# A change to a kernel

A Trainium2 kernel in raw Bass. Each change is traced through the code before it is run; then its result is given, and at the end why.

## The inputs

From the reference program:

~~~python
kernel_name = 'mk_gnn_resnorm_d4_gnn_r16_a645b5'
~~~

The reference program's inputs, by name, type and shape:

~~~text
x: float32 [3125, 64]
src: int32 [100000]
dst: int32 [100000]
edge_attr_4: float32 [100000, 4]
edge_type_9: int32 [100000]
node_vec: float32 [3125]
L0_gnn_Wq: float32 [64, 64]
L0_gnn_bq: float32 [64]
L0_gnn_Wk: float32 [64, 64]
L0_gnn_bk: float32 [64]
L0_gnn_Wv: float32 [64, 64]
L0_gnn_bv: float32 [64]
L0_gnn_Wo: float32 [64, 64]
L0_gnn_bo: float32 [64]
L0_gnn_Wf: float32 [64, 64]
L0_gnn_bf: float32 [64]
L0_gnn_gamma: float32 [64]
L0_gnn_beta: float32 [64]
L1_gnn_W: float32 [64, 64]
L1_gnn_We: float32 [3, 64]
L1_gnn_be: float32 [64]
L1_gnn_Wpre: float32 [192, 64]
L1_gnn_bpre: float32 [64]
L1_gnn_Wpost: float32 [832, 64]
L1_gnn_bpost: float32 [64]
L1_gnn_Wih: float32 [64, 192]
L1_gnn_bih: float32 [192]
L1_gnn_Whh: float32 [64, 192]
L1_gnn_bhh: float32 [192]
L2_gnn_W1a: float32 [64, 128]
L2_gnn_b1a: float32 [128]
L2_gnn_W1b: float32 [128, 128]
L2_gnn_b1b: float32 [128]
L2_gnn_W2a: float32 [128, 128]
L2_gnn_b2a: float32 [128]
L2_gnn_W2b: float32 [128, 128]
L2_gnn_b2b: float32 [128]
L2_gnn_Wlin: float32 [128, 64]
L2_gnn_blin: float32 [64]
L3_gnn_weights: float32 [3, 18, 64, 64]
L3_gnn_biases: float32 [3, 18, 64]
~~~

## The kernel

This version passes the check below. Parts that the changes do not touch are left out, as marked.

~~~python
from contextlib import ExitStack, nullcontext
import concourse.bass as bass
from concourse import mybir
F32 = mybir.dt.float32
BF16 = mybir.dt.bfloat16
I32 = mybir.dt.int32
I16 = mybir.dt.int16
U8 = mybir.dt.uint8
ALU = mybir.AluOpType
ACT = mybir.ActivationFunctionType
X_AXIS = mybir.AxisListType.X
P = 128
N, E, C, R = 3125, 100000, 64, 9
# ... lines 14 to 17 left out
SLOTS = 16
# ... lines 19 to 31 left out
EPS = 1e-5
KV = 2 * C + 3
LREC = 8 * SLOTS
GBUF = SLOTS * KV
OWN = 3 * C + 3
GROUPS = [list(range(g, min(g + 4, NB))) for g in range(0, NB, 4)]
BIASED = 7
PAIRS = [list(range(g, min(g + 2, NB))) for g in range(0, NB, 2)]
def build(nc, a, out):
    dram = lambda name, shape, dt=F32: nc.dram_tensor(name, shape, dt, kind="Internal").ap()
    rec_tab = dram("rec_tab", [E + WSLOTS, REC], I32)
    dst_tab = dram("dst_tab", [E], I32)
    ptr_tab = dram("ptr_tab", [NP])
    sorted_dst = dram("sorted_dst", [E, 1], I32)
    sorted_rec = dram("sorted_rec", [E, REC], I32)
    tmin_tab = dram("tmin_tab", [NROW], I16)
    step_tab = dram("step_tab", [STEPS], I16)
    kv_tab = dram("kv_tab", [NP, KV])
    at_tab = dram("at_tab", [NB, P, NP], BF16)
    at_pack = dram("at_pack", [NB, P, GW], I32)
    own_tab = dram("own_tab", [NP, OWN])
    b_tab = dram("b_tab", [NP, C])
    lin_tab = [dram(f"lin_tab{u}", [STEPS // 2, P, LREC]) for u in range(2)]
    x2_tab = dram("x2_tab", [NP, C])
    h1_tab = dram("h1_tab", [NP, 2 * C])
    cnt_tab = dram("cnt_tab", [NP, R])
    with ExitStack() as ctx:
        sb = lambda name, shape, dt=F32: ctx.enter_context(nc.sbuf_tensor(name, shape, dt))
        sem = lambda name: ctx.enter_context(nc.semaphore(name))
        arena = sb("arena", [P, 26600])
        def at(off, parts, *shape, dt=F32):
            n = 1
            for s in shape:
                n *= s
            v = arena[0:parts, off:off + n]
            if dt != F32:
                v = v.bitcast(dt)
            if len(shape) == 2:
                v = v.rearrange("p (a b) -> p a b", b=shape[1])
            if len(shape) == 3:
                v = v.rearrange("p (a b c) -> p a b c", b=shape[1], c=shape[2])
            return v
        rec_sb = at(0, EP, EW, REC, dt=I32)
        attr_sb = at(7500, EP, EW, 4)
        dst_sb = at(12500, EP, EW, dt=I32)
        src_sb = at(13750, EP, EW, dt=I32)
        typ_sb = at(15000, EP, EW, dt=I32)
        ownN = at(7500, P, NB, OWN)
        binned = at(16250, P, NB, BINS)
        at_least = at(22575, P, NB, BINS + 1)
        pairsN = at(24300, P, NB, NB)
        dstrow = at(19450, P, NB, ROW, dt=I32)
        junk_dve = at(22575, P, NP)
        earlier = at(25150, P, NB, NB)
        junk16 = at(22575, P, NP, dt=BF16).rearrange("p (k n) -> p k n", k=2)
        tminB = at(25775, P, NROW // 2, dt=I16)
        ind3 = at(16250, P, SP_, NB)
        indw = at(23450, P, SP_, NB)
        G = [at(0, P, SLOTS, KV), at(GBUF, P, SLOTS, KV)]
        G1 = [at(0, P, SLOTS, C), at(GBUF, P, SLOTS, C)]
        G3 = [at(0, P, SLOTS, 2 * C), at(GBUF, P, SLOTS, 2 * C)]
        prod = at(2 * GBUF, P, SLOTS, 2 * C)
        weighted = [at(6208, P, SLOTS, C + HEADS), at(21754, P, SLOTS, C + HEADS)]
        ownR = at(7296, P, NB, 3 * C)
        accV = at(12100, P, NB, C + HEADS)
        onehotA = at(19450, P, 4 * GW // 2, dt=BF16).rearrange("p (s c) -> p s c", s=4)
        onehot = at(13800, P, 4 * GW, dt=BF16).rearrange("p (r s c) -> p r s c", r=2, s=4)
        colI = at(18408, P, GW // 2, dt=I16)
        atS = at(16000, P, GW, dt=I32)
        packed = at(16600, P, GW)
        place = at(26190, P, NB, len(DIGITS))
        hsrc = at(19450, ROW, NROW, dt=I32)
        accMx = at(14100, P, NB, C)
        accMn = at(15700, P, NB, C)
        accS = at(17300, P, NB, 2 * C)
        accS1, accS2 = accS[:, :, 0:C], accS[:, :, C:]
        hh = [at(4160 + 4240 * u, P, SLOTS, C) for u in range(2)]
        hsq = [at(5184 + 4240 * u, P, C, SLOTS) for u in range(2)]
        hmax = [at(6352 + 4240 * u, P, C, SLOTS) for u in range(2)]
        hmin = [at(7376 + 4240 * u, P, C, SLOTS) for u in range(2)]
        aR = at(20500, P, NB, C)
        mpR = at(22100, P, NB, C)
        sR = at(23700, P, NB, C)
        early_aggT = [at(1024, P, 8 * P), at(3104, P, 8 * P)]
        late_aggT = [at(12640, P, 9 * P), at(20500, P, 9 * P)]
        gates_rz = [at(6400, P, 8, 2 * C), at(5184, P, 8, 2 * C), at(14100, P, 9, 2 * C)]
        gates_n = [at(25300, P, 8, 2 * C), at(4160, P, 8, 2 * C), at(15252, P, 9, 2 * C)]
        square_of = at(12640, P, 9, C)
        scrC = at(21100, P, 9, C)
        atL = [at(NP // 2 * k, P, NP // 2, dt=BF16) for k in range(5)]
        h1R = at(8000, P, NB, 2 * C)
        acc3 = at(11200, P, NB, 2 * C)
        hT = at(14400, P, NP)
        parts2 = at(11200, P, NB * 3 * C // 2, dt=BF16).rearrange("p (b k c) -> p b k c", b=NB, k=3)
        parts3 = at(17600, P, NB * 3 * C, dt=BF16).rearrange("p (b k c) -> p b k c", b=NB, k=3)
        cntR = at(22400, P, NB, 2, R)
        relb = at(15552, P, NB, C)
        cntT = at(22850, BIASED * 2 * R, 4 * P)
        sumL3 = at(23700, P, NB, C)
        rest3 = at(25300, P, 4, 2 * C)
        scr3 = at(25812, P, 4, C)
        T1 = sb("T1", [P, NP])
        T2 = sb("T2", [P, NP])
        agg = T1[:, 0:9 * 4 * C].rearrange("p (b k c) -> p b k c", b=9, k=4)
        unread_squares = T1[:, 0:9 * C].rearrange("p (b c) -> p b c", c=C)
        prodL3 = [at(14400, P, 2 * R * C), T1[:, 13 * P:13 * P + 2 * R * C]]
        acc2 = T2[:, 1024:1024 + NB * C].rearrange("p (b c) -> p b c", c=C)
        ring2 = lambda k, gi, n: T2[:, 1024 * k + GW * (gi % 2):1024 * k + GW * (gi % 2) + P * n]
        xN = sb("xN", [P, NB, C])
        x1R = sb("x1R", [P, NB, C])
        stepW = sb("step_word", [1, STEPS], I16)
        stage = T2[:, 0:NSTAGE * 4 * C].rearrange("p (s b c) -> p s b c", s=NSTAGE, b=2)
        accT = sb("accT", [P, NB, R])
        histo = sb("histo", [P, NB * R])
        rec = [sb(f"rec{u}", [P, SLOTS, REC], I32) for u in range(2)]
        wide = sb("rec_window", [P, WSLOTS, REC], I32)
        win = [sb(f"win{u}", [P, 1], I32) for u in range(2)]
        slotOK = sb("slotOK", [P, NB, SLOTS])
        nitB = sb("nitB", [P, NB])
        digit = [sb(f"digit{u}", [P, SLOTS])[:] for u in range(2)]
        code_in = [sb(f"code_in{u}", [P, SLOTS])[:] for u in range(2)]
        negdigit = [sb(f"negdigit{u}", [P, 4])[:] for u in range(2)]
        negcode = [sb(f"negcode{u}", [P, 4])[:] for u in range(2)]
        codes = sb("codes", [P, NB, 3])
        identB = sb("identB", [P, P], BF16)
        masks = [sb(f"mask{u}", [P, SLOTS])[:] for u in range(2)]
        lin = [sb(f"lin{u}", [P, 8, SLOTS]) for u in range(2)]
        row_of = [lin[u][:, 0].bitcast(I32) for u in range(2)]
        ewm, relation, neg, pos = ([lin[u][:, k] for u in range(2)] for k in (1, 2, 3, 4))
        eam = [lin[u][:, 5:8].rearrange("p k s -> p (k s)").rearrange("p (s k) -> p s k", k=3) for u in range(2)]
        eaT = [sb(f"eaT{u}", [3 * SLOTS, P])[:] for u in range(2)]
        Wshared = sb("Wshared", [P, 2 * R * C])
        Wslots = Wshared[0:3 * SLOTS, 0:SLOTS * C].rearrange("p (s c) -> p s c", c=C)
        Wsixths = Wshared[:].rearrange("p (j n r) -> p j n r", n=C, r=6)
        WeR = sb("WeR", [C, SLOTS, 3])
        score = [sb(f"score{u}", [P, SLOTS, HEADS]) for u in range(2)]
        expd = [sb(f"expd{u}", [P, SLOTS, HEADS]) for u in range(2)]
        red = sb("red", [P, 4 * C])
        rel_hot = sb("rel_hot", [P, SLOTS, R])
        rel_sum = sb("rel_sum", [P, R])
        relF = sb("relF", [P, R])
        oh_lo = sb("oh_lo", [ROW, 2, P, 8], BF16)
        hots = lambda v: v[0:ROW].bitcast(BF16).rearrange("p (c j) -> p c j", j=8)
        oh_hi = [hots(arena[:, o:o + 900]) for o in (1120, 25400)]
        lane_of = hots(arena[:, 12768:12768 + 512])
        code_of = hots(arena[:, 3140:3140 + 900])
        part = at(24000, ROW, NROW)
        code = at(24800, ROW, NROW)
        partB = sb("hist_part", [ROW, NROW], BF16)[:]
        codeB = sb("hist_code", [ROW, NROW], BF16)[:]
        htyp = at(22650, ROW, NROW, dt=I32)
        zerosb = sb("zerosb", [P, GW], BF16)
        edge_sums = sb("edge_sums", [P, 3, NB])
        ident = sb("ident", [P, P])
        nodeI = sb("nodeI", [P, NB], I32)
        nodeF = sb("nodeF", [P, NB])
        slotI = sb("slotI", [P, SLOTS], I32)
        slotF = sb("slotF", [P, SLOTS])
        relI = sb("relI", [P, R], I32)
        laneI = sb("laneI", [P, P], I16)
        codeI = sb("codeI", [P, NB * R], I16)
        gI = sb("gI", [P, SP_], I32)
        gF = sb("gF", [P, SP_])
        triU = sb("triU", [P, P])
        binI = sb("binI", [P, BINS + 1], I32)
        binF = sb("binF", [P, BINS + 1])
        reach = sb("reach", [P, BINS + 1])
# ... lines 199 to 246 left out
        tp = ctx.enter_context(nc.psum_tensor("tp", [P, 2, 512], F32))
# ... lines 248 to 261 left out
        tp_full, tp_evac = sem("tp_full"), sem("tp_evac")
# ... lines 263 to 297 left out
        attrsT_full, attrsT_ready, edge_terms = (sem(n) for n in ("attrsT_full", "attrsT_ready", "edge_terms"))
# ... lines 299 to 330 left out
        TAIL = 4
# ... lines 332 to 387 left out
        S = lambda k: small[:, k, :]
# ... lines 389 to 394 left out
        def _(sp):
# ... lines 396 to 467 left out
            pairs = sp.value_load(totI[0:1, 0:1], min_val=HI + TAIL, max_val=STEPS // 2 - 8)
# ... lines 469 to 487 left out
            pairs = sp.value_load(totI[0:1, 0:1], min_val=HI + TAIL, max_val=STEPS // 2 - 8)
# ... lines 489 to 523 left out
        def _(pool):
# ... lines 525 to 601 left out
            def gather_loop(L, buf, table):
                pairs = pool.value_load(totI[0:1, 0:1], min_val=HI + TAIL, max_val=STEPS // 2 - 8)
# ... lines 604 to 629 left out
            pairs = pool.value_load(totI[0:1, 0:1], min_val=HI + TAIL, max_val=STEPS // 2 - 8)
# ... lines 631 to 686 left out
        def _(pe):
# ... lines 688 to 762 left out
                for c in range(GW // P):
                    last = pe.transpose(tp[:, 0, c * P:(c + 1) * P], packed[:, c * P:(c + 1) * P], ident[:])
                last.then_inc(at_full, 1)
            pe.wait_ge(tp_evac, ring["tp"])
            pe.wait_ge(mm_evac, ring["mm"])
            pe.wait_ge(steps_in, 16)
            pe.wait_ge(oh_ready, 1)
            pe.wait_ge(hist_oh, 1)
            pe.matmul(hist[:, 0:NB * R], zerosb[:, 0:P], zerosb[:, 0:NB * R], start=True, stop=True)
            clear_counts()
            def count_types(g, u):
                pe.wait_ge(hist_oh, g + 2)
                for j in range(8):
                    last = pe.matmul(hist[:, 0:NB * R], oh_lo[:, u, :, j], oh_hi[u][:, :, j],
                                     start=False, stop=True, skip_group_check=True)
                last.then_inc(hist_mm, 1)
            pe.drain().then_inc(at_full, 1)
            pairs = pe.value_load(totI[0:1, 0:1], min_val=HI + TAIL, max_val=STEPS // 2 - 8)
            def step0(i, u):
                if True:
                    word = pe.value_load(stepW[0:1, bass.ds(2 * i + u, 1)], min_val=0, max_val=WMAX)
                    new = word & 32
                    pe.wait_ge(ohA_ready, 2 * i + u + 1)
                    count_slots(onehotA).then_inc(ohA_summed, 1)
                    with pe.If(new > 0):
                        pe.wait_ge(a_copied, finished(word))
                        clear_counts()
                    for q in range(3):
                        pe.wait_ge(oh_ready, 6 * i + 3 * u + q + 2)
                        count_slots(onehot[:, (u + q) % 2]).then_inc(oh_summed, 1)
                    with pe.If(new > 0):
                        transpose_counts(finished(word))
            def attended(g, copied):
                pe.wait_ge(tp_evac, copied)
                product_group([(P, (C * j, C * (j + 1)), [(T1[0:C + 1, sum_cols(b)], Wo[:])])
                               for j, b in enumerate(g)])
            def transpose_front(g):
                k = ring["tp"]
                pe.wait_ge(tp_evac, k)
                for j, b in enumerate(g):
                    last = pe.transpose(tp[0:C, 1, j * P:(j + 1) * P], sR[:, b], ident[:])
                last.then_inc(tp_full, 1)
                ring["tp"] = k + 1
            front = front_pairs(pe)
            with aligned(pe, 0, front) as i:
                for u in range(2):
                    step0(i, u)
            for t in range(2 * TAIL):
                step0(front + t // 2, t % 2)
                if t == 0:
                    pe.wait_ge(sums_done, WV)
                    for g in HALVES[0]:
                        transpose_front(g)
                    attended(GROUPS[0], ring["tp"])
                    attended(GROUPS[1], ring["tp"])
                if t == 2:
                    attended(GROUPS[2], ring["tp"])
            pe.wait_ge(ohA_ready, 2 * pairs + 1)
            count_slots(onehotA).then_inc(ohA_summed, 1)
            transpose_counts(NB)
            pe.wait_ge(at_ready, NB + 1)
            pe.wait_ge(sums_done, WV + 1)
            pe.wait_ge(tp_evac, ring["tp"])
            for gi, g in enumerate(HALVES[1]):
                transpose_group([sR[:, b] for b in g])
                if gi == 1:
                    pe.wait_ge(ones_back, 1)
                if gi:
                    attended(HALVES[1][gi - 1], ring["tp"] - 1)
            attended(HALVES[1][-1], ring["tp"])
            pe.wait_ge(mm_evac, ring["mm"])
            a_and_root = Wabm[:].rearrange("k (t c) -> k t c", c=C)[:, 0:3:2]
            for half, done, parts in zip(HALVES, (X1A, X1), (B_PARTS[0:2], B_PARTS[2:])):
                pe.wait_ge(x_done, done)
                for g in half:
                    transpose_group([x1R[:, b] for b in g])
                pe.wait_ge(tp_evac, ring["tp"])
                for part in parts:
                    product_group([(P, (C * j, C * (j + 1)), [(T2[0:C + 1, cols(b)], Wabm[:, C:2 * C])])
                                   for j, b in enumerate(part)])
# ... lines 843 to 864 stand in the diff
            pe.wait_ge(edges_counted, 1)
            pe.matmul(l3[:, 2, 0:1], ones[:], totF[:, 0:1], start=True, stop=True).then_inc(edges_known, 1)
            front = front_pairs(pe)
            with pe.Fori(HI, front) as i:
                for u in range(2):
                    step1(i, u, False)
            def sums_in(c, b, h):
                return agg[:, b - CHUNKS[c][0][0], 2 * h:2 * h + 2].rearrange("p a c -> p (a c)")
            def transpose_into(bank, aps):
                for j, ap in enumerate(aps):
                    last = pe.transpose(bank[0:ap.shape[1], j * P:(j + 1) * P], ap, ident[:])
                last.then_inc(tp_full, 1)
                ring["tp"] += 1
            def early_transposes(c):
                pe.wait_ge(sums_done, AGG[c])
                pe.wait_ge(mm_evac, MM_AGG[c])
                for h in range(2):
                    if h:
                        pe.wait_ge(act_r, SPREAD + c + 1)
                    for k, g in enumerate(CHUNKS[c]):
                        transpose_into(early_banks[2 * h + k], [sums_in(c, b, h) for b in g])
            def early_mix(c):
                pe.wait_ge(tp_evac, ring["tp"])
                lo = CHUNKS[c][0][0]
                for k, g in enumerate(CHUNKS[c]):
                    for j, b in enumerate(g):
                        for h in range(2):
                            last = pe.matmul(early_banks[k][:, P * j:P * (j + 1)], early_aggT[h][:, cols(b - lo)],
                                             Wagg[:, h].rearrange("p a c -> p (a c)"), start=(h == 0), stop=(h == 1))
# ... lines 894 to 900 stand in the diff
                    early_mix(0)
                if t == 5:
                    early_transposes(1)
                if t == 6:
                    early_mix(1)
                    pe.wait_ge(sums_done, OUT[0])
                    for k, g in enumerate(CHUNKS[0]):
                        transpose_into(early_banks[2 + k], [sR[:, b] for b in g])
            outs = [ring["tp"]]
            def transpose_sums(c):
                pe.wait_ge(sums_done, AGG[c])
                for h in range(2):
                    if h:
                        pe.wait_ge(act_r, SPREAD + c + 1)
                    for g in CHUNKS[c]:
                        transpose_group([sums_in(c, b, h) for b in g])
            def mix_sums(c, copied):
                pe.wait_ge(tp_evac, copied)
                lo = CHUNKS[c][0][0]
                for g in CHUNKS[c]:
                    product_group([(P, (P * j, P * (j + 1)),
                                    [(late_aggT[h][:, cols(b - lo)], Wagg[:, h].rearrange("p a c -> p (a c)"))
                                     for h in range(2)])
                                   for j, b in enumerate(g)])
            def transpose_out(c):
                pe.wait_ge(sums_done, OUT[c])
                for g in CHUNKS[c]:
                    transpose_group([sR[:, b] for b in g])
            def gate_products(c, copied):
                pe.wait_ge(tp_evac, copied)
                for k in range(GATED[c], GATED[c + 1]):
                    if k >= 4:
                        pe.wait_ge(gate_used, k - 3)
                    bank = gate_banks[k % 4]
                    for j, b in enumerate(PAIRS[k]):
                        pe.matmul(bank[:, 4 * C * j:4 * C * (j + 1)], onesB[:], gate_bias[:], start=True, stop=False)
                        last = pe.matmul(bank[:, 4 * C * j:4 * C * (j + 1)], T2[:, cols(b)], Wgate[:],
                                         start=False, stop=True)
                    last.then_inc(gate_full, 1)
            transpose_out(1)
            outs.append(ring["tp"])
            gate_products(0, outs[0])
            gate_products(1, outs[1])
            transpose_sums(2)
            mix_sums(2, ring["tp"])
            transpose_out(2)
            gate_products(2, ring["tp"])
            pe.wait_ge(gate_used, len(PAIRS))
            def conv_begin(c, b):
                n = NB * c + b
                depth = len(conv_banks[c])
                pe.wait_ge(at_in[n % 5], 16 * (n // 5 + 1))
                if n >= 4:
                    pe.wait_ge(conv_evac, NB * c + b - depth + 1)
            def conv_terms(c, b, lo, hi):
                parts = parts3 if c else parts2
                w = parts.shape[2] * parts.shape[3]
                n = NB * c + b
                for t in range(lo, hi):
                    last = pe.matmul(conv_banks[c][b % len(conv_banks[c])][:, 0:w], atL[n % 5][:, cols(t)],
                                     parts[:, t].rearrange("p k c -> p (k c)"), start=(t == 0), stop=(t == NB - 1))
                if hi == NB:
                    last.then_inc(conv_full, 1)
            span = lambda g: slice(g[0] * P, (g[-1] + 1) * P)
            zT, hTs = {}, {}
            def first_z(gi):
                pe.wait_ge(z_done, gi + 1)
                transpose_group([sR[:, b] for b in GROUPS[gi]])
                zT[gi] = ring["tp"]
            def first_a(gi):
                pe.wait_ge(tp_evac, zT[gi])
                product_group([(P, (0, P * len(GROUPS[gi])), [(W1a[:], T1[0:C, span(GROUPS[gi])])])])
            def first_b(gi):
                pe.wait_ge(mm_evac, MM_MLP[0] + 2 * gi + 1)
                n = len(GROUPS[gi])
                product_group([(P, (0, P * n), [(W1b[:], ring2(0, gi, n))])])
            def first_h(gi):
                pe.wait_ge(mm_evac, MM_MLP[0] + 2 * gi + 2)
                transpose_group([hT[:, cols(b)] for b in GROUPS[gi]])
            def second_z(gi):
# ... lines 981 to 1153 left out
        def _(act):
            row = lambda v: v.rearrange("(a n) -> a n", a=1)
            ring = {"tp": 0, "mm": 0, "q": 0}
            def copy_transposed(dst, n, width):
                k = ring["tp"]
                act.wait_ge(tp_full, k + 1)
                act.activation(dst, tp[0:width, k % 2, 0:n], ACT.Copy).then_inc(tp_evac, 1)
# ... lines 1161 to 1204 left out
            act.activation(nv[:], nv[:], ACT.Ln, bias=ones[:, 0:1], accum_out=lsum[:, 0:1]).then_inc(edge_full, 1)
            k = 1 + len(PAIRS)
            act.wait_ge(mm_full, k + 1)
            act.activation(Wabm[0:C], mm[0:C, k % 2, 0:3 * C], ACT.Copy).then_inc(mm_evac, 1)
            def copy_counts(done):
                act.wait_ge(at_full, done)
                act.activation(packed, l3[:, 0, :], ACT.Copy).then_inc(a_copied, 1)
            def copy_tiles(done):
                act.wait_ge(at_out, 16 * done)
                act.wait_ge(at_full, done + 1)
                act.activation(atS, tp[:, 0, :], ACT.Copy).then_inc(at_ready, 1)
# ... lines 1216 to 1218 left out
            pairs = act.value_load(totI[0:1, 0:1], min_val=HI + TAIL, max_val=STEPS // 2 - 8)
            def std(lo=0, hi=NB):
                asked()
                act.activation(S(STD_)[:, lo:hi], S(VAR_)[:, lo:hi], ACT.Sqrt, bias=epsb[:], scale=1.0 / C).then_inc(
                    act_r, 1)
            first, second = ((half[0][0], half[-1][-1] + 1) for half in HALVES)
            def copy_sums_of(g, bank):
# ... lines 1226 to 1228 left out
                act.activation(T1[0:C, lo:lo + P * len(g)], tp[0:C, bank, 0:P * len(g)], ACT.Copy).then_inc(tp_evac, 1)
                ring["tp"] = k + 1
            def step0(i, u):
# ... lines 1232 to 1234 left out
                    act.wait_ge(ohA_summed, 2 * i + u + 1)
                    copy_counts(finished(word))
                act.wait_ge(lin_ready, 2 * i + u + 1)
                act.dma_start(lin_tab[u][bass.ds(i, 1)].rearrange("a p n -> (a p) n"),
                              lin[u][:].rearrange("p k s -> p (k s)")).then_inc(lin_out[u], 16)
                act.wait_ge(score_ready, 2 * i + u + 1)
                act.activation(expd[u][:], score[u][:], ACT.Exp, scale=1.0 / 8.0).then_inc(exp_ready, 1)
                act.wait_ge(ohA_operands, 2 * i + u + 1)
                act.wait_ge(ohA_summed, 2 * i + u + 1)
                for j in range(0, 4, 2):
                    for k in range(2):
                        act.activation(distance[k], colI, ACT.Abs, bias=negcode[u][:, j + k:j + k + 1])
                    act.drain()
                    for k in range(2):
                        last = act.activation(onehotA[:, j + k], distance[k], ACT.Relu,
                                              scale=negdigit[u][:, j + k:j + k + 1],
                                              bias=digit[u][:, SLOTS - 4 + j + k:SLOTS - 3 + j + k])
                    if j == 0:
                        act.drain()
                last.then_inc(ohA_ready, 1)
                with act.If(new > 0):
                    copy_tiles(finished(word))
            front = front_pairs(act)
            with aligned(act, 0, front) as i:
                for u in range(2):
                    step0(i, u)
            for t in range(2 * TAIL):
                step0(front + t // 2, t % 2)
                if t == 0:
                    for g in HALVES[0]:
                        copy_sums_of(g, 1)
                if t == 5:
                    std(*first)
            act.wait_ge(ohA_summed, 2 * pairs + 1)
            copy_counts(NB)
            copy_tiles(NB)
            for gi, g in enumerate(HALVES[1]):
                copy_sums_of(g, ring["tp"] % 2)
                if gi == 1:
                    std(*first)
            MM_A = 2 + len(PAIRS) + len(GROUPS)
            def take_b(k):
                part = B_PARTS[k]
                bank = MM_A + k + (3 if k >= 2 else 0)
                s = slice(part[0], part[-1] + 1)
                act.wait_ge(mm_full, bank + 1)
                act.activation(sR[:, s].rearrange("p b c -> p (b c)"), mm[:, bank % 2, 0:C * len(part)],
                               ACT.Copy).then_inc(mm_evac, 1)
                act.drain().then_inc(ab_done, 1)
            def take_a(gi):
                g = GROUPS[gi]
                bank = MM_A + gi + (2 if gi < 3 else 4)
                s = slice(g[0], g[-1] + 1)
                v = mm[:, bank % 2].rearrange("p (b c) -> p b c", c=2 * C)[:, 0:len(g)]
                act.wait_ge(mm_full, bank + 1)
                act.activation(aR[:, s], v[:, :, 0:C], ACT.Copy)
                act.activation(mpR[:, s], v[:, :, C:], ACT.Copy).then_inc(mm_evac, 1)
            def copy_half(half):
                for g in half:
                    copy_transposed(T2[0:C, g[0] * P:(g[-1] + 1) * P], P * len(g), C)
            copy_half(HALVES[0])
            std(*second)
            for k in range(2):
                take_b(k)
            for gi in range(2):
                take_a(gi)
            std(*second)
            take_a(2)
            copy_half(HALVES[1])
            for k in range(2, 4):
                take_b(k)
            for gi in range(3, NG):
                take_a(gi)
            pairs = act.value_load(totI[0:1, 0:1], min_val=HI + TAIL, max_val=STEPS // 2 - 8)
            def unpack(i):
                act.wait_ge(pack_split, i + 2)
                act.wait_ge(at_stored, 16 * (i + 1))
                sums = lambda k: edge_sums[:, k, bass.ds(i, 1)]
                act.activation(a_un3[:, 0], digits_of(even_sb)[:, 0:3], ACT.Copy, accum_out=sums(0))
                act.activation(a_un3[:, 1], digits_of(odd_sb)[:, 0:3], ACT.Copy, accum_out=sums(1))
# ... lines 1315 to 1327 stand in the diff
                    if more:
                        act.wait_ge(hmin_ready, 2 * i + u + 2)
                        act.dma_start(lin[u][:, 1:].rearrange("p k s -> p (k s)"),
                                      lin_tab[u][bass.ds(i + 1, 1)].rearrange("a p n -> (a p) n")[:, SLOTS:]).then_inc(
                            attrs_in[u], 16)
                if with_unpack:
                    unpack(i)
            act.wait_ge(bias_clear, 1)
            act.dma_start(Wrel[C:], a["L3_gnn_weights"][2].rearrange("r k n -> k r n")).then_inc(rel_in, 16)
            for k in range(BIASED):
                act.dma_start(rel_bias[2 * R * k:2 * R * (k + 1), k], a["L3_gnn_biases"][2]).then_inc(rel_in, 16)
            for j, k in enumerate(("ih", "hh")):
                act.dma_start(gate_rows[:, j], row(a["L1_gnn_b" + k])).then_inc(gate_rows_in, 16)
# ... lines 1341 to 1346 stand in the diff
            def chunk_std(c):
                lo, hi = CHUNKS[c][0][0], CHUNKS[c][-1][-1] + 1
                asked()
                act.activation(agg[:, 0:hi - lo, 3], accS2[:, lo:hi], ACT.Sqrt, bias=epsb[:]).then_inc(act_r, 1)
            def copy_from(bank, dst, n, width):
                k = ring["tp"]
                act.wait_ge(tp_full, k + 1)
                act.activation(dst, bank[0:width, 0:n], ACT.Copy).then_inc(tp_evac, 1)
                ring["tp"] = k + 1
            def early_copies(c):
                lo = CHUNKS[c][0][0]
                for h in range(2):
                    for k, g in enumerate(CHUNKS[c]):
                        copy_from(early_banks[2 * h + k], early_aggT[h][:, (g[0] - lo) * P:(g[-1] + 1 - lo) * P],
                                  P * len(g), P)
            front = front_pairs(act)
            with act.Fori(HI, front) as i:
                for u in range(2):
# ... lines 1365 to 1371 stand in the diff
                    early_copies(0)
                if t == 4:
                    chunk_std(1)
                if t == 5:
                    early_copies(1)
                if t == 6:
                    for k, g in enumerate(CHUNKS[0]):
                        copy_from(early_banks[2 + k], T2[C:2 * C, g[0] * P:(g[-1] + 1) * P], P * len(g), C)
            def copy_sums(c):
                lo = CHUNKS[c][0][0]
                for h in range(2):
                    for g in CHUNKS[c]:
                        copy_transposed(late_aggT[h][:, (g[0] - lo) * P:(g[-1] + 1 - lo) * P], P * len(g), P)
            def copy_out(c):
                for g in CHUNKS[c]:
                    copy_transposed(T2[C:2 * C, g[0] * P:(g[-1] + 1) * P], P * len(g), C)
            def take_gates(c):
                lo = CHUNKS[c][0][0]
                for k in range(GATED[c], GATED[c + 1]):
                    pair = PAIRS[k]
                    b = slice(pair[0] - lo, pair[-1] + 1 - lo)
                    v = gate_banks[k % 4].rearrange("p (b c) -> p b c", c=4 * C)[:, 0:len(pair)]
                    act.wait_ge(gate_full, k + 1)
                    act.activation(gates_rz[c][:, b], v[:, :, 0:2 * C], ACT.Sigmoid)
                    act.activation(gates_n[c][:, b], v[:, :, 2 * C:], ACT.Copy).then_inc(gate_used, 1)
            def square_sums(c):
                asked()
                lo = CHUNKS[c][0][0]
                for b in range(lo, CHUNKS[c][-1][-1] + 1):
                    act.activation(unread_squares[:, b - lo], xN[:, b], ACT.Square, accum_out=S(VAR_)[:, b:b + 1])
                act.drain().then_inc(act_r, 1)
            def chunk_tanh(c):
                s = slice(CHUNKS[c][0][0], CHUNKS[c][-1][-1] + 1)
                asked()
                act.activation(sR[:, s], sR[:, s], ACT.Tanh).then_inc(act_r, 1)
            act.activation(unread[:], epsb[:], ACT.Sigmoid)
            copy_out(1)
            act.wait_ge(sums_done, OUT[1])
            take_gates(0)
            take_gates(1)
            chunk_std(2)
            copy_sums(2)
            chunk_tanh(0)
            chunk_tanh(1)
            copy_out(2)
            take_gates(2)
            square_sums(0)
            square_sums(1)
            chunk_tanh(2)
            std(0, 16)
            std(16, 25)
            def relu(gi, k, dst, n, bias):
                act.wait_ge(mm_full, k + 1)
                act.activation(dst, mm[:, k % 2, 0:n], ACT.Relu, bias=bcol[:, bias:bias + 1]).then_inc(mm_evac, 1)
            def first_z(gi):
                g = GROUPS[gi]
                copy_transposed(T1[0:C, g[0] * P:(g[-1] + 1) * P], P * len(g), C)
            def first_a(gi):
                n = len(GROUPS[gi])
                relu(gi, MM_MLP[0] + 2 * gi, ring2(0, gi, n), P * n, 0)
            def first_b(gi):
                g = GROUPS[gi]
                relu(gi, MM_MLP[0] + 2 * gi + 1, hT[:, g[0] * P:(g[-1] + 1) * P], P * len(g), 1)
            def first_h(gi):
                g = GROUPS[gi]
                copy_transposed(h1R[:, g[0]:g[-1] + 1].rearrange("p b c -> p (b c)"), P * len(g), P)
            for gi in range(NG - 2):
                first_z(gi)
                first_a(gi)
                first_b(gi)
                first_h(gi)
            first_z(NG - 2)
            first_a(NG - 2)
            first_z(NG - 1)
            first_b(NG - 2)
            first_a(NG - 1)
            first_h(NG - 2)
            first_b(NG - 1)
            first_h(NG - 1)
            def copy_single(dst, n, width):
                act.wait_ge(tp_full, ring["tp"] + 1)
                act.activation(dst, tp[0:width, 0, 0:n], ACT.Copy).then_inc(tp_evac, 1)
                ring["tp"] += 1
            act.wait_ge(counts_ready, 1)
            def scale_terms(b):
# ... lines 1457 to 1460 left out
                for k in range(6):
                    r = SIXTH[0] + k
                    last = act.activation(prodL3[side].rearrange("p (c r) -> p c r", c=C)[:, :, r],
                                          rel_banks[bank_of[p, 0, side]][:, 0:6 * C].rearrange("p (c r) -> p c r", c=C)[:, :, k],
                                          ACT.Copy, scale=cntR[:, b].rearrange("p a r -> p (a r)")[:, r:r + 1])
                last.then_inc(l3_usedA, 1)
            def take_bias(q):
                lo, hi = BIASED * q, min(BIASED * (q + 1), NB)
                act.wait_ge(bias_full, q + 1)
                act.activation(relb[:, lo:hi].rearrange("p b c -> p (b c)"), l3[:, q % 3, 0:C * (hi - lo)],
                               ACT.Copy).then_inc(bias_ready, 1)
            for s in range(NB):
                if s == 4:
                    act.wait_ge(cntT_full, 1)
                    rows = 2 * R * (NB - 3 * BIASED)
                    act.activation(cntT[:, 0:3 * P], l3[0:BIASED * 2 * R, 2, 0:3 * P], ACT.Copy)
                    act.activation(cntT[0:rows, 3 * P:], l3[0:rows, 2, 3 * P:], ACT.Copy)
# ... lines 1478 to 1518 left out
        def _(dve):
# ... lines 1520 to 1776 left out
            ts(totI[:, 0:1], totI[:, 0:1], float(HI + TAIL), None, op0=ALU.max)
            d()
            ts(totI[:, 3:4], totI[:, 0:1], -float(TAIL), None, op0=ALU.add)
# ... lines 1780 to 1903 left out
            def step0(i, u):
# ... lines 1905 to 1921 left out
                ts(pos[u], masks[u], 1.0, -BIG, op0=ALU.subtract, op1=ALU.mult)
# ... lines 1923 to 1951 left out
            pairs = dve.value_load(totI[0:1, 0:1], min_val=HI + TAIL, max_val=STEPS // 2 - 8)
            front = front_pairs(dve)
            with aligned(dve, 0, front) as i:
# ... lines 1955 to 2007 left out
            for t in range(2 * TAIL):
                step0(front + t // 2, t % 2)
# ... lines 2010 to 2100 left out
            def step1(i, u, with_hist):
                blk = block_in(word[u])
                h = hh[u]
                wait_rows(LOOP1, u)
                tt(h, G1[u], aR[:, bass.ds(blk, 1), :].to_broadcast([P, SLOTS, C]), ALU.add)
                dve.wait_ge(attrs_in[u], 16 * (i + 1))
                prepare_step(2 * i + u + 1, 1 - u)
                d().then_inc(LOOP1.free, 1)
                tt(h, h, bc(ewm[u], C), ALU.mult)
                tt(rel_hot[:], bc(relation[u], R), bm(relF[:], SLOTS), ALU.is_equal)
                d()
                red_(rel_sum[:], rel_hot[:].rearrange("p s r -> p r s"), X_AXIS, ALU.add)
                d()
                v_ = accT[:, bass.ds(blk, 1), :]
                tt(v_, v_, rel_sum[:].unsqueeze(1), ALU.add)
                dve.wait_ge(edge_terms, 2 * i + u + 1)
                tt(h, h, mm[:].rearrange("p a (s c) -> p (a s) c", c=C), ALU.add).then_inc(h_ready, 1)
                if with_hist:
                    for j in range(2):
                        type_hots(2 * (2 * i + u) + j, j)
                if with_hist and u == 0:
                    dve.wait_ge(pack_in, 16 * (i + 1))
                    dve.wait_ge(pack_cast, i + 1)
                    ts(even_sb, pack_sb, 0x070707, None, op0=ALU.bitwise_and)
                    ts(odd_sb, pack_sb, 3, 0x071F1F, op0=ALU.logical_shift_right, op1=ALU.bitwise_and)
                    ts(top_sb, pack_sb[:, 0:P], 22, 3, op0=ALU.logical_shift_right, op1=ALU.bitwise_and)
                    d().then_inc(pack_split, 1)
                add_step(2 * i + u, 1 - u)
                end_step(u)
            with aligned(dve, 0, HI) as i:
                for u in range(2):
                    step1(i, u, True)
# ... lines 2133 to 2136 left out
            front = front_pairs(dve)
            with dve.Fori(HI, front) as i:
                for u in range(2):
                    step1(i, u, False)
# ... lines 2141 to 2218 left out
            for t in range(2 * TAIL):
                step1(front + t // 2, t % 2, False)
# ... lines 2221 to 2270 left out
            def sum_loop(L, buf, acc, w):
# ... lines 2272 to 2280 left out
                pairs = dve.value_load(totI[0:1, 0:1], min_val=HI + TAIL, max_val=STEPS // 2 - 8)
# ... lines 2282 to 2439 left out
~~~

## The check

Each version is built for the chip and then run in the instruction-level simulator with its race detector on. The run must end, and the outputs must be finite and agree with the reference within bounds. A version can fail by a data race, a semaphore race, a deadlock, NaN or inf, wrong values, a read of memory that it has not written, or a refusal by the build. The simulator fills memory that was never written with NaN and refuses most reads of bytes that still belong to an earlier tile.

## Change 1, to the kernel above

~~~diff
--- before.py
+++ after.py
@@ -843,22 +843,26 @@
                 for g in half:
                     product_group([(P, (2 * C * j, 2 * C * (j + 1)), [(T2[0:C + 1, cols(b)], a_and_root)])
                                    for j, b in enumerate(g)])
-            def step1(i, u, with_hist):
+            def turn_attrs(i, u):
                 pe.wait_ge(attrs_in[u], 16 * (i + 1))
                 pe.matmul(tp[0:3 * SLOTS, u, 0:P], eam[u].rearrange("p s k -> p (s k)"), ident[:],
                           start=True, stop=True).then_inc(attrsT_full, 1)
+            def step1(i, u, with_hist, more=True):
                 pe.wait_ge(attrsT_ready, 2 * i + u + 1)
                 pe.wait_ge(h_ready, 2 * i + u + 1)
                 for j in range(2):
                     last = pe.matmul(mm[:, j, :], eaT[u], Wslots[:, 8 * j:8 * j + 8].rearrange("p s c -> p (s c)"),
                                      start=True, stop=True)
                 last.then_inc(edge_terms, 1)
+                if more:
+                    turn_attrs(i + u, 1 - u)
                 if with_hist:
                     for j in range(2):
                         count_types(2 * (2 * i + u) + j, j)
             pe.wait_ge(mm_evac, ring["mm"])
             pe.wait_ge(w_diag, 1)
             pairs = pe.value_load(totI[0:1, 0:1], min_val=HI + TAIL, max_val=STEPS // 2 - 8)
+            turn_attrs(0, 0)
             with aligned(pe, 0, HI) as i:
                 for u in range(2):
                     step1(i, u, True)
@@ -894,7 +898,7 @@
                     last.then_inc(mm_full, 1)
                     ring["mm"] += 1
             for t in range(2 * TAIL):
-                step1(front + t // 2, t % 2, False)
+                step1(front + t // 2, t % 2, False, more=t < 2 * TAIL - 1)
                 if t == 1:
                     early_transposes(0)
                 if t == 2:
@@ -1315,13 +1319,16 @@
                 act.activation(a_un[:, 6 * GW:], digits_of(top_sb)[:, 0], ACT.Copy, accum_out=sums(2))
                 act.drain().then_inc(pack_cast, 1)
                 act.dma_start(at_tab[bass.ds(i, 1)].rearrange("a p n -> (a p) n"), a_un).then_inc(at_stored, 16)
-            def step1(i, u, with_unpack, more=True):
+            def copy_attrs(g, u):
+                act.wait_ge(attrsT_full, g + 1)
+                act.activation(eaT[u], tp[0:3 * SLOTS, u, 0:P], ACT.Copy).then_inc(attrsT_ready, 1)
+            def step1(i, u, with_unpack, more=True, follow=True):
                 if True:
-                    act.wait_ge(attrsT_full, 2 * i + u + 1)
-                    act.activation(eaT[u], tp[0:3 * SLOTS, u, 0:P], ACT.Copy).then_inc(attrsT_ready, 1)
                     act.wait_ge(h_ready, 2 * i + u + 2)
                     act.activation(hsq[u].rearrange("p c s -> p s c"), hh[u], ACT.Square)
                     for dst, bias in ((hmax[u], neg[u]), (hmin[u], pos[u])):
+                        if bias is pos[u] and follow:
+                            copy_attrs(2 * i + u + 1, 1 - u)
                         for s in range(SLOTS):
                             last = act.activation(dst[:, :, s], hh[u][:, s], ACT.Identity, bias=bias[:, s:s + 1])
                     last.then_inc(hmin_ready, 1)
@@ -1341,6 +1348,7 @@
             asked()
             act.activation(S(LOGD_), S(LOGD_), ACT.Ln, bias=ones[:, 0:1]).then_inc(act_r, 1)
             act.activation(unread[:], epsb[:], ACT.Sqrt)
+            copy_attrs(0, 0)
             with aligned(act, 0, HI) as i:
                 for u in range(2):
                     step1(i, u, u == 0)
@@ -1365,7 +1373,7 @@
                     step1(i, u, False)
             act.wait_ge(at_stored, 16 * (NB + 1))
             for t in range(2 * TAIL):
-                step1(front + t // 2, t % 2, False, more=t < 2 * TAIL - 2)
+                step1(front + t // 2, t % 2, False, more=t < 2 * TAIL - 2, follow=t < 2 * TAIL - 1)
                 if t == 0:
                     chunk_std(0)
                 if t == 1:
~~~

### Trace

1. The hunks in order.
- PE `step1`: the wait on `attrs_in[u]` and the matmul into `tp[0:48, u, 0:128]` (+1 `attrsT_full`) move into `turn_attrs(i, u)`. `step1` calls `turn_attrs(i + u, 1 - u)` after `edge_terms` and before `count_types`.
- PE before the HI loop: `turn_attrs(0, 0)`.
- PE tail: `more=t < 2 * TAIL - 1`, so t = 7 turns nothing.
- ACT `step1`: the wait on `attrsT_full` and the copy into `eaT[u]` (+1 `attrsT_ready`) leave the top of the step. `copy_attrs(2*i+u+1, 1-u)` stands between the `hmax` and `hmin` activations.
- ACT before the HI loop: `copy_attrs(0, 0)`.
- ACT tail: `follow=t < 2 * TAIL - 1`.

2. Indices, with g = 2i+u. At u = 0, `turn_attrs(i, 1)` is edge step g+1. At u = 1, `turn_attrs(i + 1, 0)` is again g+1. The first trips on PE give: pre-loop turn 0 into bank 0; step 0 turns 1 into bank 1; step 1 turns 2 into bank 0, waiting `attrs_in[0]` at 32. ACT gives: pre-loop copy waits `attrsT_full` 1; step 0 copies 1 with a wait of 2; step 1 copies 2 with a wait of 3. PE step g still waits `attrsT_ready` g+1, which is met by copy g. The numbers agree. The Fori loop starts at HI with turn 2·HI made by the last trip of the HI loop, so no turn is skipped or doubled.

3. The last trips, TAIL = 4. PE at t = 6 is u = 0, i = front+3, and waits `attrs_in[1]` at 16·(front+4). ACT issues that load at t = 5, i = front+2, u = 1, where `more=t < 2 * TAIL - 2` is 5 < 6. PE at t = 5 needs `attrs_in[0]` at 16·(front+4), issued by ACT at t = 4. ACT's last copy is at t = 6 for the step of t = 7, and neither engine adds one at t = 7. The ends match.

4. Can PE overwrite a `tp` bank that ACT has yet to read? Turn g+1 writes bank 1−u, last holding turn g−1. PE passed `pe.wait_ge(attrsT_ready, 2 * i + u + 1)` earlier in the same step; g+1 increments, all from the one ACT queue, cover copy g−1. ACT's copy g reads the other bank and is already complete by the same wait, so no PSUM collision arises either. For turn 0 and turn 1, the preceding half loop has `pe.wait_ge(tp_evac, ring["tp"])` after its last transposes, before the products. Closed.

5. Can ACT overwrite `eaT[1-u]` while PE reads it? Its last reader is PE step g−1. ACT step g has passed `act.wait_ge(h_ready, 2 * i + u + 2)`. DVE makes that increment only after `dve.wait_ge(edge_terms, 2 * i + u + 1)`, and `edge_terms` sits on the last matmul of step g that reads `eaT`. The Trainium skill, on the Tensor Engine page, states that MATMULs start and end in program order, so step g−1's reads are over. `copy_attrs(0, 0)` stands immediately before the loop, the place where the former first copy stood. Closed.

6. Can the next load overwrite `eam[u]` during its turn? ACT issues the load for `lin[u]` at the end of step g. Turn g read `eam[u]`, and ACT waited `attrsT_full` g+1 in step g−1 (or before the loop), an increment on the reading matmul itself. DVE's uses of `ewm[u]` and `relation[u]` come before its `h_ready`. ACT's own `neg[u]` and `pos[u]` reads are covered by `act.wait_ge(hmin_ready, 2 * i + u + 2)`. Closed.

7. ACT no longer waits for `attrsT_full` at the top. Are `neg[u]` and `pos[u]` loaded before it reads them? The wait of g+1 was met in step g−1, and PE had waited the whole DMA count before that turn. DVE also waits `attrs_in[u]` before `h_ready`. Two routes cover it.

8. Does `bias is pos[u]` hold exactly once? `pos` is a list built once by the comprehension, and the tuple carries the very object `pos[u]`; `neg[u]` is a different one. The copy is emitted once, before the `hmin` loop, and `last` for `hmin_ready` is still the final `hmin` activation.

9. Is there a cycle? PE step g, after `edge_terms`, waits for the load of g+1, which ACT issues at the end of step g−1. ACT step g−1 needs `h_ready` g+1 (DVE step g−1, fed by PE step g−1's `edge_terms`) and turn g (PE step g−1). All of these precede. ACT step g then needs turn g+1, which PE makes without needing anything from ACT step g. The chain always steps backward.

10. `count_types` now stands behind the turn. If DVE's type hots for step g need counts of step g−1, those sit behind turn g, which needs ACT's load at the end of step g−2. That load is issued before `unpack` in the same step (`if more:` precedes `if with_unpack:`). `unpack(i)` waits on `pack_split` from DVE step 2i; that step's hots could need PE counts of step 2i−1, behind turn 2i, whose load left ACT in step 2i−2 before `unpack(i-1)`. No circle. The body of `type_hots` is left out, but counts of an earlier step are reachable in this way.

11. Between the loops PE waits `edges_counted`. ACT's last HI step needs turn 2·HI, and PE makes it inside the HI loop before that wait. The load for it leaves ACT in step (HI−1, 0) before its unpack. Closed.

12. Tail extras. PE t = 1 makes turn t = 2 before `early_transposes(0)`, so ACT's step t = 1 completes and reaches `early_copies(0)`. PE t = 2 waits for ACT's load at t = 1, issued before those copies. PE t = 3 waits for ACT's load at t = 2, after `early_copies(0)`, which needs only PE's t = 1 transposes. ACT's `chunk_std(1)` at t = 4 follows its load, so PE's turn at t = 5 does not wait on it. PE t = 6 needs ACT's load at t = 5, after `chunk_std(1)`; PE's `early_transposes(1)` at t = 5 already needs that `act_r`. No new circle.

13. Can the early turn meet the tail's banks? The definition of `early_banks` is left out. The attribute turn keeps to `tp` alone, and printed code gives no overlap. After the tail, `transpose_out(1)` writes `tp` once PE has passed `attrsT_ready` for the last copy at t = 7. Closed on the printed lines.

14. `attrs_in[u]` as a semaphore: the next load on it leaves only after PE (via `attrsT_full`) and DVE (via `h_ready`) have seen the present count, so only one load per semaphore is in flight. The DMA page of the Trainium skill warns against two loads sharing a semaphore; that does not occur. The moved operands, an fp32 matmul into PSUM and an ACT copy from PSUM to SBUF, keep legal forms.

15. Weighing. The riskiest new access is ACT's early write of `eaT[1-u]`, closed by `act.wait_ge(h_ready, 2 * i + u + 2)` together with DVE's wait on `edge_terms`. The PE write of the other `tp` bank is closed by the wait on `attrsT_ready`. Counts match at both ends and no cycle was found. The remaining doubt lies in the omitted bank definitions and `type_hots`. The forecast is a pass.

Verdict before the run: it passes the check (chance of passing: 90 in 100).

### Result

The version failed with a data race.

~~~text
RaceCondition: Single-core race (core 0)
READ(arena) without proper synchronization with prior op WRITE(arena) which is Activation instruction #2833, but this READ is only synchronized with Activation instructions through #2829.
Prior Instruction I-8040 : ACT Activation wait:S[tp_full]>=25 out=[dt.float32@arena_set+3104:[[26600, 128], [1, 512]]] in=[dt.float32@l3_set+1024:[[1536, 128], [1, 512]], 0, 1, 0] func=ActivationFunctionType.Copy  update:S[tp_evac]++1
Current Instruction I-12122 : DVE TensorTensor out=[dt.float32@arena_set+8400:[[26600, 128], [1, 1024]]] in=[dt.float32@arena_set+2096:[[26600, 128], [1, 1024]], dt.float32@arena_set:R[DVE_tmp_12129][[26600, 128], [0, 16], [1, 64]]] op=AluOpType.add 
~~~

## Trying a fix

The message pairs ACT's copy into early_aggT[1], columns 3104 to 3615, with DVE's read of G1[1], 2096 to 3119: 16 columns overlap. DVE reads G1[1] at the top of an odd tail step. Formerly ACT's attribute copy for the even step stood behind early_copies, so attrsT_ready, PE and edge_terms told DVE that those writes had ended. The moved copy_attrs call in step1 precedes early_copies; DVE is covered only through #2829, likely the last hmin activation. Which chunk supplied wait 25 rests on omitted counts. A repair must place the next attrsT_ready behind ACT's tail extras. early_copies(0), early_copies(1), both chunk_std calls and the T2 copies at t = 6 lost the same edge. Placing the copy after them mends all, without a new semaphore.

~~~diff
--- before.py
+++ after.py
@@ -1374,5 +1374,5 @@
             act.wait_ge(at_stored, 16 * (NB + 1))
             for t in range(2 * TAIL):
-                step1(front + t // 2, t % 2, False, more=t < 2 * TAIL - 2, follow=t < 2 * TAIL - 1)
+                step1(front + t // 2, t % 2, False, more=t < 2 * TAIL - 2, follow=t in (2, 3))
                 if t == 0:
                     chunk_std(0)
@@ -1386,4 +1386,6 @@
                     for k, g in enumerate(CHUNKS[0]):
                         copy_from(early_banks[2 + k], T2[C:2 * C, g[0] * P:(g[-1] + 1) * P], P * len(g), C)
+                if t in (0, 1, 4, 5, 6):
+                    copy_attrs(2 * (front + t // 2) + t % 2 + 1, 1 - t % 2)
             def copy_sums(c):
                 lo = CHUNKS[c][0][0]
~~~

PE cannot raise edge_terms for the following step until ACT has finished the extras, so DVE's later read is ordered again. Steps 0 to 6 still make one copy each, and step 7 none. PE finishes each early transpose before it needs the delayed copy, as formerly, so no new cycle appears. The risk is another order that the omitted DVE lines drew from the old place, in the loops or at t = 2 and 3; it is judged small. Chance of passing: 86 in 100.

The patched version passed the check.

The run confirms that ordering the tail's copies ends the reported race; the patched version was not run on a chip. The columns stay shared, so the cure is order. "A repair must place the next attrsT_ready behind" is too strong: `early_aggT[1]` from 3120 would end before `hh[0]` at 4160. Only t = 1 and 5 fill `early_aggT`. The Pool lines that gather rows into `G1[1]` are left out, so the printed code does not show how those gathers are ordered against ACT's writes of the 16 shared columns; for that the patch rests on the passed check. Five tail steps lose the early copy.

## Why change 1 failed

The deciding rule comes from the message: a read must be synchronized with a prior write of its bytes. Before the change, the position of one increment in ACT's queue supplied that order for the views sharing slot 15, channels 48 to 63. The Trainium skill's overview also calls unsynchronized concurrent access a real hazard, so a chip is exposed. No run here shows wrong values from it.

The trace in hindsight. No step compared arena offsets. Step 12 met the place, "ACT's step t = 1 completes and reaches `early_copies(0)`", but tested it only for cycles. Step 13 asked about the tail's PSUM banks alone and ended "Closed on the printed lines" without looking at the SBUF destinations of those copies.

Step 5 traced `edge_terms` back for `eaT` only. The old increment also published every ACT compute instruction before it, the tail's `early_copies` included.

The printed `GBUF = SLOTS * KV`, `G1` and `early_aggT` were enough to find the shared columns, and the `early_copies(0)` call in the tail enough to follow the lost order. Step 15's "riskiest new access" was therefore the wrong one, and its remaining doubt, "the omitted bank definitions and `type_hots`", also looked away from the printed arena offsets. The index counts of steps 2 and 3 hold, and the patched version still makes one copy in each of the tail steps 0 to 6.

To carry over. When an increment moves earlier on its engine's queue, list the instructions it used to follow and now precedes, and compare the bytes they read and write in SBUF, and the banks and quadrants they touch in PSUM, with what the waiting engines touch next. Overlapping views may have been ordered only through that increment.
